# A change to a kernel

A Trainium2 kernel in raw Bass. Each change is traced through the code before it is run; then its result is given, and at the end why.

## The inputs

From the reference program:

~~~python
kernel_name = 'mk_audio_tower_d1_tok_audfeat768_r4_5dee88'
~~~

The reference program's inputs, by name, type and shape:

~~~text
x: float32 [64, 90, 250]
L0_tok_W: float32 [192, 1440]
L0_tok_b: float32 [192]
L0_attn_W_qkv: float32 [192, 576]
L0_attn_b_qkv: float32 [576]
L0_ffn_norm_scale: float32 [192]
L0_ffn_gate_w: float32 [16, 192]
L0_ffn_gate_b: float32 [16]
L0_ffn_mlp1_w: float32 [16, 768, 192]
L0_ffn_mlp1_b: float32 [16, 768]
L0_ffn_mlp2_w: float32 [16, 192, 384]
L0_ffn_mlp2_b: float32 [16, 192]
~~~

## The kernel

This version passes the check below. Parts that the changes do not touch are left out, as marked.

~~~python
from contextlib import ExitStack
import concourse.bass as bass
from concourse import mybir
F32 = mybir.dt.float32
F16 = mybir.dt.float16
I32 = mybir.dt.int32
U32 = mybir.dt.uint32
ALU = mybir.AluOpType
ACT = mybir.ActivationFunctionType
AX = mybir.AxisListType
CLIPS, CHANNELS, PATCH, SEQ = 64, 90, 16, 15
TOKENS = CLIPS * SEQ
TILES = 8
TT = TOKENS // TILES
FEAT = CHANNELS * PATCH
FC = 12
FK = FEAT // FC
H = 192
HC = 2
HK = H // HC
E, K, I = 16, 4, 384
IC = I // 128
SLOTS = 128
SLOT_BITS = 7
MT = TOKENS * K // SLOTS + E - 1
PAIRS = TILES * K
AHEAD = 2
EPS = 1e-5
LIMIT, ALPHA = 7.0, 1.702
SCALE = 1.0 / float(H) ** 0.5
OFF_CLIP = -1.0e30
ROW = H + E
W1E = HC * 2 * I
W2E = IC * H
RING = 3
GATHERS = 4
GROUP = 4
SETTLED = 12
HELD = 4
FIRST = (0, 2, 6, FC)
EARLY = TILES - 2
POOL_EVERY = 3
def audio_tower_kernel(nc, x, tok_w, tok_b, qkv_w, qk_b, v_b, norm_scale, gate_w, gate_b,
                       w1, b1, w2, b2, out):
    ctx = ExitStack()
    with ctx:
        def sb(name, shape, dt=F32):
            return ctx.enter_context(nc.sbuf_tensor(name, shape, dt))
        def sem(name):
            return ctx.enter_context(nc.semaphore(name))
        t_rows = nc.dram_tensor("t_rows", (TOKENS, ROW), F32).ap()
        w1_sb = sb("w1_sb", [128, E * W1E])
        w2_sb = sb("w2_sb", [128, E * W2E])
        tokw = sb("tokw", [128, FC * H])
        tokw_sb = tokw[0:FK, :].rearrange("p (c n) -> p c n", c=FC)
        qkvw = sb("qkvw", [128, HC * (3 * H + 2)])
        qkvw_sb = qkvw[0:HK, :].rearrange("p (c n) -> p c n", c=HC)
        gatew_sb = sb("gatew_sb", [HK, HC, E])
        b2_sb = sb("b2_sb", [E, H])
        tokb_sb = sb("tokb_sb", [TT, H])
        vb_sb = sb("vb_sb", [TT, H])
        qkb_sb = sb("qkb_sb", [HK, 4])
        nscale_sb = sb("nscale_sb", [TT, H])
        gateb_sb = sb("gateb_sb", [TT, E])
        ident = sb("ident", [128, 128])
        clip_mask = sb("clip_mask", [TT, TT])
        before = sb("before", [TT, SLOTS], F16)
        ones = sb("ones", [TT, SLOTS], F16)
        iota_e = sb("iota_e", [TT, E])
        iota_s = sb("iota_s", [TT, SLOTS], F16)
        token_id = sb("token_id", [TT, TILES])
        pad_row = sb("pad_row", [SLOTS, 2])
        lower = sb("lower", [E, TILES, E], F16)
        eps_sb = sb("eps_sb", [TT, 1])
        minus_half = sb("minus_half", [TT, 1])
        uc = sb("uc", [TT, 2, H])
        x_sb = sb("x_sb", [FK, RING * FC * TT])
        h = sb("h", [TT, TILES, H])
        hn_all = sb("hn_all", [128, TILES * H])
        hn = hn_all[0:TT, :].rearrange("p (i n) -> p i n", i=TILES)
        ln2_all = sb("ln2_all", [128, TILES * H])
        ln2 = ln2_all[0:TT, :].rearrange("p (i n) -> p i n", i=TILES)
        bn = sb("bn", [TT, TILES, 6])
        mv = sb("mv", [TT, TILES, 2])
        mv2 = sb("mv2", [TT, TILES, 2])
        var_eps = sb("var_eps", [TT, TILES])
        rstd = sb("rstd", [TT, TILES])
        var2 = sb("var2", [TT, TILES, 2])
        rstd2 = sb("rstd2", [TT, TILES, 2])
        hT = sb("hT", [HK, 2, HC, TT])
        tT = sb("tT", [HK, 2, HC, TT])
        key_all = sb("key_all", [128, 2 * HC * TT])
        key = key_all[0:HK, :].rearrange("p (b m t) -> p b m t", b=2, m=HC)
        fold = sb("fold", [HK, HC, H])
        fold_k = sb("fold_k", [HK, HC])
        fold_q = qkvw_sb[:, :, 3 * H + 1]
        fold_1 = sb("fold_1", [TT, 1])
        int_sb = key_all[:, 0:3 * 160].bitcast(I32).rearrange("p (a n) -> p a n", a=3)
        v = sb("v", [TT, 2, H + 1])
        sm = sb("sm", [TT, TT])
        nmax = sb("nmax", [TT, TILES])
        prob = sb("prob", [TT, TT])
        psums = sb("psums", [TT, TILES])
        rsum = sb("rsum", [TT, TILES])
        probT = sb("probT", [TT, TT])
        logits = sb("logits", [TT, TILES, E])
        top = sb("top", [TT, TILES, 8])
        topi = sb("topi", [TT, TILES, 8], U32)
        topif = sb("topif", [TT, TILES, K])
        nh = TILES * K * E
        hot = tokw[0:TT, 0:nh].rearrange("p (i k e) -> p i k e", i=TILES, k=K)
        prod = tokw[0:TT, nh:2 * nh].rearrange("p (i k e) -> p i k e", i=TILES, k=K)
        hot3 = tokw[0:TT, 0:nh].rearrange("p (c e) -> p c e", e=E)
        prod3 = tokw[0:TT, nh:2 * nh].rearrange("p (c e) -> p c e", e=E)
        mask = sb("mask", [TT, TILES, E], F16)
        dv = sb("dv", [TT, TILES, K])
        ev = sb("ev", [TT, TILES, K])
        es = sb("es", [TT, TILES])
        route = sb("route", [TT, TILES, K])
        comb = sb("comb", [TT, TILES, E])
        comb_prod = qkvw[0:TT, 0:K * TILES * E].rearrange("p (k i e) -> p k i e", k=K, i=TILES)
        combT = sb("combT", [E, TILES, TT])
        cnt_i = tokw[0:E, 2 * nh:2 * nh + 2 * TT].bitcast(I32).rearrange("p (a t) -> p a t", a=2)
        cnt_t = sb("cnt_t", [E, TT], F16)
        cnt_c = sb("cnt_c", [E, 1])
        upto = sb("upto", [E, E], F16)
        iota_c = sb("iota_c", [E, MT])
        ended = sb("ended", [E, MT], F16)
        o = K * TILES * E
        pos_i = qkvw[0:TT, o:o + 3 * PAIRS].bitcast(I32).rearrange("p (a c) -> p a c", a=3)
        pos_lo = qkvw[0:TT, o + 3 * PAIRS:o + 4 * PAIRS]
        pos_hi = qkvw[0:TT, o + 4 * PAIRS:o + 5 * PAIRS].bitcast(F16)[:, 0:PAIRS]
        owner = sb("owner", [1, -(-MT // GROUP) * GROUP], I32)
        pad_now = sb("pad_now", [SLOTS, MT])
        get_row = sb("get_row", [SLOTS, MT], U32)
        put_row = sb("put_row", [SLOTS, MT], U32)
        xg = [hn_all[:, c * ROW:(c + 1) * ROW] for c in range(GATHERS)]
        ysb = [hn_all[:, GATHERS * ROW + c * H:GATHERS * ROW + (c + 1) * H] for c in range(RING)]
        weight = sb("weight", [SLOTS, GATHERS])
        xT = sb("xT", [HK + 1, 2, HC, SLOTS])
        glu, lin, sig, gs = (ln2_all[:, n * I:(n + 1) * I] for n in range(4))
        aT = tokw[:, 2 * nh:2 * nh + 2 * I].rearrange("p (b n) -> p b n", b=2)
        x_ring = x_sb[:, :].rearrange("p (r c t) -> p r c t", r=RING, c=FC)
        half = x_sb[:, :].bitcast(F16)
        nl = PAIRS * SLOTS
        nr = PAIRS * MT
        lo_hot = half[:, 0:nl].rearrange("p (c s) -> p c s", c=PAIRS)
        hi_val = half[:, nl:nl + 2 * nr].rearrange("p (c v m) -> p c v m", c=PAIRS, v=2)
        o = (nl + 2 * nr) // 2
        stage = x_sb[0:HK + 1, 0:2 * W1E].rearrange("p (b c n) -> p b c n", b=2, c=HC)
        landed = x_sb[0:1, o:o + 2 * MT].bitcast(I32).rearrange("p (b m) -> p b m", b=2)
        before_it = x_sb[0:1, o + 2 * MT:o + 2 * (2 * MT + RING)].bitcast(I32).rearrange("p (b m) -> p b m", b=2)
        o += 2 * (2 * MT + RING)
        owned = x_sb[0:1, o:o + MT].bitcast(I32)
        bank = [ctx.enter_context(nc.psum_tensor(f"bank{n}", [128, 512], F32)) for n in range(8)]
        ps_emb = [bank[int(i == 1)][0:TT, 0:H] for i in range(TILES)]
        ps_hT = bank[2][0:HK, 0:HC * TT].rearrange("p (c t) -> p c t", c=HC)
        o = HC * (H + 1)
        ps_fold = bank[3][0:HK, 0:o].rearrange("p (c n) -> p c n", c=HC)
        ps_fold_k = bank[3][0:HK, o:o + HC]
        ps_fold_1 = bank[3][0:TT, o + HC:o + HC + 1]
        ps_key = bank[3][0:HK, 0:HC * TT].rearrange("p (c t) -> p c t", c=HC)
        ps_v = bank[4][0:TT, 0:H + 1]
        ps_s = bank[5][0:TT, 0:TT]
        ps_pT = bank[6][0:TT, 0:TT]
        ps_o = bank[7][0:TT, 0:H]
        late = [bank[int(i < TILES - 1)] for i in range(TILES)]
        ps_tT = [late[i][0:HK, 0:HC * TT].rearrange("p (c t) -> p c t", c=HC) for i in range(TILES)]
        ps_gate = [late[i][0:TT, HC * TT:HC * TT + E] for i in range(TILES)]
        ps_end = bank[7][0:E, 0:1]
        ps_owner = bank[7][0:1, 1:1 + MT]
        ps_rank = bank[4][0:TT, 0:TILES * E]
        ps_cnt = bank[5][0:E, 0:TT]
        ps_rows = bank[6][0:SLOTS, 0:2 * MT]
        ps_cT = [bank[n][0:E, 0:4 * TT].rearrange("p (c t) -> p c t", c=4) for n in (0, 1)]
        ps_b2 = [bank[n][0:TT, 0:2 * H].rearrange("p (c t) -> p c t", c=2) for n in (3, 2, 4, 5)]
        ps_glu = bank[0][:, 0:I]
        ps_lin = bank[1][:, 0:I]
        ps_xT = bank[3][0:HK, 0:HC * SLOTS].rearrange("p (c t) -> p c t", c=HC)
        ps_y = bank[4][:, 0:H]
        s_x = [sem(f"s_x{c}") for c in range(RING)]
        s_first = [sem(f"s_first{n}") for n in range(len(FIRST) - 1)]
        s_small = sem("s_small")
        s_qkvw = sem("s_qkvw")
        s_b1 = sem("s_b1")
        s_w = [sem(f"s_w{e}") for e in range(E)]
        s_ready = sem("s_ready")
        N_SMALL = 5
        s_tokb = sem("s_tokb")
        s_pool = sem("s_pool")
        s_const = sem("s_const")
        s_iotas = sem("s_iotas")
        s_emb = sem("s_emb")
        s_h = sem("s_h")
        s_stat = sem("s_stat")
        s_rstd = sem("s_rstd")
        s_hn = sem("s_hn")
        s_hT = sem("s_hT")
        s_hTc = sem("s_hTc")
        s_fold = sem("s_fold")
        s_foldc = sem("s_foldc")
        s_mask_c = sem("s_mask_c")
        s_key = sem("s_key")
        s_v = sem("s_v")
        s_keyc = sem("s_keyc")
        s_vc = sem("s_vc")
        s_s = sem("s_s")
        s_sm = sem("s_sm")
        s_nmax = sem("s_nmax")
        s_prob = sem("s_prob")
        s_pT = sem("s_pT")
        s_pTc = sem("s_pTc")
        s_o = sem("s_o")
        s_h2 = sem("s_h2")
        s_stat2 = sem("s_stat2")
        s_rstd2 = sem("s_rstd2")
        s_rms = sem("s_rms")
        s_vb = sem("s_vb")
        s_u = sem("s_u")
        s_t = sem("s_t")
        s_trow = sem("s_trow")
        s_tT = sem("s_tT")
        s_tTc = sem("s_tTc")
        s_gate = sem("s_gate")
        s_logit = sem("s_logit")
        s_top = sem("s_top")
        s_topi = sem("s_topi")
        s_rsum = sem("s_rsum")
        s_bn = sem("s_bn")
        s_dve = sem("s_dve")
        s_mask = sem("s_mask")
        s_rank = sem("s_rank")
        s_dv = sem("s_dv")
        s_ev = sem("s_ev")
        s_route = sem("s_route")
        s_comb = sem("s_comb")
        s_cT = sem("s_cT")
        s_cTc = sem("s_cTc")
        s_b2 = sem("s_b2")
        s_b2c = sem("s_b2c")
        s_cntc = sem("s_cntc")
        s_cnt = sem("s_cnt")
        s_end = sem("s_end")
        s_ended = sem("s_ended")
        s_own = sem("s_own")
        s_owner = sem("s_owner")
        s_apart = sem("s_apart")
        s_free = sem("s_free")
        s_uses = sem("s_uses")
        s_pos = sem("s_pos")
        s_hi = sem("s_hi")
        s_hi_val = sem("s_hi_val")
        s_hot = sem("s_hot")
        s_hot_pool = sem("s_hot_pool")
        s_rows = sem("s_rows")
        s_table = sem("s_table")
        s_base = sem("s_base")
        s_got = [sem(f"s_got{c}") for c in range(GATHERS)]
        s_put = [sem(f"s_put{c}") for c in range(RING)]
        s_base_out = sem("s_base_out")
        s_weight = sem("s_weight")
        s_xT = sem("s_xT")
        s_xTc = sem("s_xTc")
        s_glu = sem("s_glu")
        s_gluc = sem("s_gluc")
        s_sig = sem("s_sig")
        s_lin = sem("s_lin")
        s_linc = sem("s_linc")
        s_gs = sem("s_gs")
        s_a = sem("s_a")
        s_here = sem("s_here")
        s_stage_0 = sem("s_stage_0")
        s_stage_1 = sem("s_stage_1")
        s_y = sem("s_y")
        s_yc = sem("s_yc")
        def owners(engine, g):
            n = min(GROUP, MT - GROUP * g)
            _, found = nc.values_load_multi_w_load_instructions(
                owner[0:1, GROUP * g:GROUP * g + n], engines=[engine], min_val=0, max_val=E - 1,
                skip_runtime_bounds_check_because="owner is a count of 0 or more, held to E - 1")
            return found
        block = ctx.enter_context(nc.Block())
        @block.sync
        def _(sp):
            for n in range(len(FIRST) - 1):
                c = slice(FIRST[n], FIRST[n + 1])
                sp.dma_start(tokw_sb[:, c, :], tok_w[:, c, :]).then_inc(s_first[n], 16)
                sp.dma_start(x_ring[:, 0, c], x[0][:, c, :]).then_inc(s_first[n], 16)
            def load_expert(e):
                sp.dma_start(w1_sb[0:HK, e * W1E:(e + 1) * W1E], w1[e]).then_inc(s_w[e], 16)
                sp.dma_start(w2_sb[:, e * W2E:(e + 1) * W2E], w2[e]).then_inc(s_w[e], 16)
            sp.dma_start(tokb_sb[:, :], tok_b.broadcast_to([TT, H])).then_inc(s_tokb, 16)
            sp.dma_start(qkvw_sb[:, :, 0:3 * H + 1], qkv_w).then_inc(s_qkvw, 16)
            sp.dma_start(qkb_sb[:, :], qk_b).then_inc(s_qkvw, 16)
            sp.dma_start(vb_sb[:, :], v_b.broadcast_to([TT, H])).then_inc(s_small, 16)
            for i in range(1, TILES):
                if i >= RING:
                    sp.wait_ge(s_emb, i - RING + 1)
                sp.dma_start(x_ring[:, i % RING], x[i]).then_inc(s_x[i % RING], 16)
                if i == 1:
                    sp.dma_start(nscale_sb[:, :], norm_scale.broadcast_to([TT, H])).then_inc(s_small, 16)
                    sp.dma_start(gateb_sb[:, :], gate_b.broadcast_to([TT, E])).then_inc(s_small, 16)
                    sp.dma_start(gatew_sb[:, :, :], gate_w).then_inc(s_small, 16)
                    sp.dma_start(b2_sb[:, :], b2).then_inc(s_small, 16)
                if i == RING:
                    sp.dma_start(w1_sb[HK:HK + 1, :].rearrange("p (e c n) -> p e c n", e=E, c=HC)[:, :, HC - 1, :],
                                 b1).then_inc(s_b1, 16)
                if i > RING:
                    load_expert(i - RING - 1)
            for e in range(TILES - RING - 1, E):
                if e == E - HELD:
                    sp.wait_ge(s_b2c, 4)
                    sp.dma_start(out[0:TOKENS, :].rearrange("(i p) n -> p i n", p=TT), h[:, :, :]).then_inc(s_base_out, 16)
                load_expert(e)
            for e in range(E):
                sp.wait_ge(s_w[e], 32)
                sp.sem_inc(s_ready, 1)
            sp.wait_ge(s_base_out, 16)
            for c in range(RING):
                sp.wait_ge(s_put[c], 16 * len(range(c, MT, RING)))
        @block.gpsimd
        def _(pool):
            n = 0
            def link(ins):
                nonlocal n
                n += 1
                ins.then_inc(s_pool, 1)
                pool.wait_ge(s_pool, n)
            g = nc.gpsimd
            link(g.memset(eps_sb[:, :], EPS))
            link(g.memset(minus_half[:, :], -0.5))
            link(g.memset(ident[:, :], 0.0))
            g.affine_select(out=ident[:, :], in_=ident[:, :], compare_op=ALU.not_equal, fill=1.0, base=0,
                            pattern=[[-1, 128]], channel_multiplier=1).then_inc(s_const, 1)
            link(g.memset(clip_mask[:, :], 0.0))
            cm = clip_mask[:, :].rearrange("p (b w) -> p b w", w=SEQ)
            link(g.affine_select(out=cm, in_=cm, compare_op=ALU.is_ge, fill=OFF_CLIP, base=0,
                                 pattern=[[-SEQ, TT // SEQ], [0, SEQ]], channel_multiplier=1))
            g.affine_select(out=cm, in_=cm, compare_op=ALU.is_ge, fill=OFF_CLIP, base=SEQ - 1,
                            pattern=[[SEQ, TT // SEQ], [0, SEQ]], channel_multiplier=-1).then_inc(s_const, 1)
            g.memset(ones[:, :], 1.0).then_inc(s_const, 1)
            link(g.memset(before[:, :], 1.0))
            g.affine_select(out=before[:, :], in_=before[:, :], compare_op=ALU.is_ge, fill=0.0, base=-1,
                            pattern=[[1, SLOTS]], channel_multiplier=-1).then_inc(s_const, 1)
            link(g.memset(lower[:, :, :], float(SLOTS)))
            g.affine_select(out=lower[:, :, :], in_=lower[:, :, :], compare_op=ALU.is_ge, fill=0.0, base=-1,
                            pattern=[[0, TILES], [1, E]], channel_multiplier=-1).then_inc(s_const, 1)
            link(g.memset(upto[:, :], 1.0))
            g.affine_select(out=upto[:, :], in_=upto[:, :], compare_op=ALU.is_ge, fill=0.0, base=0,
                            pattern=[[1, E]], channel_multiplier=-1).then_inc(s_const, 1)
            pool.wait_ge(s_const, 6)
            g.memset(xT[HK:HK + 1, :, :, :], 1.0).then_inc(s_const, 1)
            pool.wait_ge(s_const, 7)
            g.iota(int_sb[:, 0, :], pattern=[[1, 160]], base=0, channel_multiplier=0).then_inc(s_iotas, 1)
            g.iota(int_sb[:, 1, 0:TILES], pattern=[[TT, TILES]], base=0, channel_multiplier=1).then_inc(s_iotas, 1)
            g.iota(int_sb[:, 2, 0:1], pattern=[[1, 1]], base=TOKENS, channel_multiplier=1).then_inc(s_iotas, 1)
            def root(i):
                pool.wait_ge(s_stat, i + 1)
                link(g.tensor_tensor(var_eps[:, i:i + 1], mv[:, i, 1:2], eps_sb[:, :], ALU.add))
                g.tensor_tensor(rstd[:, i:i + 1], var_eps[:, i:i + 1], minus_half[:, 0:1], ALU.pow).then_inc(s_rstd, 1)
            def v_bias(i):
                pool.wait_ge(s_hn, i + 1)
                g.tensor_tensor(h[:, i, :], h[:, i, :], vb_sb[:, :], ALU.add).then_inc(s_vb, 1)
            def root2(i):
                pool.wait_ge(s_stat2, i + 1)
                link(g.tensor_scalar(var2[:, i, 1:2], mv2[:, i, 1:2], 1.0 + EPS, EPS * EPS, ALU.mult, ALU.add))
                g.tensor_tensor(rstd2[:, i, 1:2], var2[:, i, 1:2], minus_half[:, 0:1], ALU.pow).then_inc(s_rms, 1)
                link(g.tensor_tensor(var2[:, i, 0:1], mv2[:, i, 1:2], eps_sb[:, :], ALU.add))
                g.tensor_tensor(rstd2[:, i, 0:1], var2[:, i, 0:1], minus_half[:, 0:1], ALU.pow).then_inc(s_rstd2, 1)
            def add_norm2(i):
                pool.wait_ge(s_rstd2, i + 1)
                link(g.tensor_scalar(ln2[:, i, :], h[:, i, :], mv2[:, i, 0:1], rstd2[:, i, 0:1],
                                     ALU.subtract, ALU.mult))
                pool.wait_ge(s_u, i + 1)
                g.tensor_tensor(h[:, i, :], h[:, i, :], ln2[:, i, :], ALU.add).then_inc(s_base, 1)
# ... lines 376 to 402 left out
            def gather(m, slot):
                g.indirect_dma_start(out=xg[slot], out_offset=None, in_=t_rows,
                                     in_offset=bass.IndirectOffsetOnAxis(ap=get_row[:, m:m + 1], axis=0),
                                     ).then_inc(s_got[slot], 16)
# ... lines 407 to 444 left out
            def copy_hT(i):
                act.wait_ge(s_hT, i + 1)
                if i >= 2:
                    act.wait_ge(s_v, i - 1)
                    act.wait_ge(s_s, i - 1)
                a.copy(hT[:, i % 2], ps_hT).then_inc(s_hTc, 1)
            def softmax(i):
                act.wait_ge(s_nmax, i + 1)
                if i >= 1:
                    act.wait_ge(s_pT, i)
                a.activation(prob[:, :], sm[:, :], ACT.Exp, bias=nmax[:, i:i + 1],
                             accum_out=psums[:, i:i + 1]).then_inc(s_prob, 1)
            def copy_pT(i):
                act.wait_ge(s_pT, i + 1)
                if i >= 1:
                    act.wait_ge(s_o, i)
                a.copy(probT[:, :], ps_pT).then_inc(s_pTc, 1)
            def copy_v(i):
                act.wait_ge(s_v, i + 1)
                if i >= 2:
                    act.wait_ge(s_o, i - 1)
                a.copy(v[:, i % 2, :], ps_v).then_inc(s_vc, 1)
            def copy_tT(i):
                act.wait_ge(s_tT, i + 1)
                if i >= 2:
                    act.wait_ge(s_gate, i - 1)
                a.copy(tT[:, i % 2], ps_tT[i]).then_inc(s_tTc, 1)
            def store_t(i):
                act.wait_ge(s_t, i + 1)
                act.dma_start(t_rows[i * TT:(i + 1) * TT, 0:H], hn[:, i, :]).then_inc(s_trow, 16)
# ... lines 475 to 507 left out
            def copy_xT(j):
                act.wait_ge(s_xT, j + 1)
                if j >= 2:
                    act.wait_ge(s_lin, j - 1)
                a.copy(xT[0:HK, j % 2], ps_xT).then_inc(s_xTc, 1)
            def copy_weight(j):
                if j >= GATHERS:
                    act.wait_ge(s_yc, j + 1 - GATHERS)
                slot = j % GATHERS
                a.copy(weight[:, slot:slot + 1], xg[slot][:, bass.ds(experts[j] + H, 1)]).then_inc(s_weight, 1)
            def stage_half(j):
                if j == 0:
                    act.wait_ge(s_rows, 1)
                act.wait_ge(s_here, min(j, SETTLED) + 1)
                if j >= 2:
                    act.wait_ge(s_lin, j - 1)
                if j % GROUP == 0:
                    experts.extend(owners(mybir.EngineType.Activation, j // GROUP))
                a.copy(stage[0:HK, j % 2, 0, :], w1_sb[0:HK, bass.ds(experts[j] * W1E, 2 * I)]).then_inc(s_stage_0, 1)
            def copy_y(j):
                act.wait_ge(s_y, j + 1)
                if j >= RING:
                    act.wait_ge(s_put[j % RING], 16 * (j // RING))
                act.wait_ge(s_weight, j + 1)
                slot = j % GATHERS
                a.activation(ysb[j % RING], ps_y, ACT.Copy, scale=weight[:, slot:slot + 1]).then_inc(s_yc, 1)
# ... lines 534 to 550 left out
        def _(dve):
            d = nc.vector
            n = 0
            def link(ins):
                nonlocal n
                n += 1
                ins.then_inc(s_dve, 1)
                dve.wait_ge(s_dve, n)
            dve.wait_ge(s_iotas, 3)
            d.tensor_copy(iota_e[:, :], int_sb[0:TT, 0, 0:E])
            d.tensor_copy(iota_s[:, :], int_sb[0:TT, 0, 0:SLOTS])
            d.tensor_copy(token_id[:, :], int_sb[0:TT, 1, 0:TILES])
            d.tensor_copy(iota_c[:, :], int_sb[0:E, 0, 0:MT])
# ... lines 564 to 566 left out
            def embed(i):
                dve.wait_ge(s_emb, i + 1)
                d.tensor_tensor(h[:, i, :], ps_emb[i], tokb_sb[:, :], ALU.add).then_inc(s_h, 1)
                dve.wait_ge(s_h, i + 1)
                link(d.bn_stats(bn[:, i, :], h[:, i, :]))
                d.bn_aggr(mv[:, i, :], bn[:, i, :]).then_inc(s_stat, 1)
            def normalise(i):
                dve.wait_ge(s_rstd, i + 1)
                d.tensor_scalar(hn[:, i, :], h[:, i, :], mv[:, i, 0:1], rstd[:, i:i + 1],
                                ALU.subtract, ALU.mult).then_inc(s_hn, 1)
            def scores(i):
                dve.wait_ge(s_s, i + 1)
                dve.wait_ge(s_vc, i + 1)
                if i >= 1:
                    dve.wait_ge(s_prob, i)
                d.scalar_tensor_tensor(out=sm[:, :], in0=ps_s, scalar=v[:, i % 2, H:H + 1], in1=clip_mask[:, :],
                                       op0=ALU.add, op1=ALU.add).then_inc(s_sm, 1)
                if i >= 1:
                    d.reciprocal(rsum[:, i - 1:i], psums[:, i - 1:i]).then_inc(s_rsum, 1)
                dve.wait_ge(s_sm, i + 1)
                d.tensor_reduce(nmax[:, i:i + 1], sm[:, :], AX.X, ALU.max, negate=True).then_inc(s_nmax, 1)
            def copy_key(i):
                dve.wait_ge(s_key, i + 1)
                if i >= 2:
                    dve.wait_ge(s_s, i - 1)
                d.scalar_tensor_tensor(out=key[:, i % 2], in0=ps_key, scalar=SCALE,
                                       in1=fold_k[:, :].unsqueeze(2).to_broadcast([HK, HC, TT]),
                                       op0=ALU.mult, op1=ALU.add).then_inc(s_keyc, 1)
            def add_gate_bias(j):
                dve.wait_ge(s_gate, j + 1)
                dve.wait_ge(s_rms, j + 1)
                d.scalar_tensor_tensor(out=logits[:, j, :], in0=ps_gate[j], scalar=rstd2[:, j, 1:2],
                                       in1=gateb_sb[:, :], op0=ALU.mult, op1=ALU.add).then_inc(s_logit, 1)
            def largest(j):
                dve.wait_ge(s_logit, j + 1)
                d.max(top[:, j, :], logits[:, j, :]).then_inc(s_top, 1)
            def their_experts(j):
                dve.wait_ge(s_top, j + 1)
                d.max_index(topi[:, j, :], top[:, j, :], logits[:, j, :]).then_inc(s_topi, 1)
# ... lines 606 to 625 left out
                d.scalar_tensor_tensor(out=uc[:, i % 2, :], in0=h[:, i, :], scalar=mv2[:, i, 0:1],
                                       in1=nscale_sb[:, :], op0=ALU.subtract, op1=ALU.mult).then_inc(s_u, 1)
            def normalise2(i):
                dve.wait_ge(s_rms, i + 1)
                dve.wait_ge(s_u, i + 1)
                d.tensor_scalar(hn[:, i, :], uc[:, i % 2, :], rstd2[:, i, 1:2], None, ALU.mult).then_inc(s_t, 1)
            for i in range(AHEAD):
                embed(i)
                normalise(i)
            def hots(lo, hi):
                c = slice(K * lo, K * hi)
                link(d.tensor_copy(topif[:, lo:hi, :], topi[:, lo:hi, 0:K]))
                link(d.tensor_tensor(hot3[:, c], topif[:, lo:hi, :].rearrange("p i k -> p (i k)").unsqueeze(2)
                                     .to_broadcast([TT, K * (hi - lo), E]),
                                     iota_e[:, :].unsqueeze(1).to_broadcast([TT, K * (hi - lo), E]), ALU.is_equal))
                with nc.allow_low_precision("counts of 0 and 1 are exact"):
                    d.tensor_reduce(mask[:, lo:hi, :], hot[:, lo:hi, :, :].rearrange("p i k e -> p i e k"), AX.X,
                                    ALU.add).then_inc(s_mask, 1)
            dve.wait_ge(s_const, 2)
            dve.wait_ge(s_small, 16 * N_SMALL)
            dve.wait_ge(s_foldc, 4)
            d.tensor_scalar(clip_mask[:, :], clip_mask[:, :], fold_1[:, :], None, ALU.add).then_inc(s_mask_c, 1)
            dve.wait_ge(s_mask_c, 1)
            for i in range(TILES + 2):
                if 1 <= i <= TILES:
                    scores(i - 1)
                if i >= 2:
                    residual_and_pick(i - 2, i - 4)
                if i + AHEAD < TILES:
                    embed(i + AHEAD)
                if i < TILES:
                    copy_key(i)
                if i == TILES:
                    dve.wait_ge(s_prob, TILES)
                    d.reciprocal(rsum[:, i - 1:i], psums[:, i - 1:i]).then_inc(s_rsum, 1)
                if i == TILES + 1:
                    dve.wait_ge(s_topi, EARLY)
                    hots(0, EARLY)
                if 2 <= i < TILES + 1:
                    normalise2(i - 2)
                if i + AHEAD < TILES:
                    normalise(i + AHEAD)
            normalise2(TILES - 1)
            for step in (add_gate_bias, largest):
                step(TILES - 2)
                step(TILES - 1)
            dve.wait_ge(s_top, TILES)
            d.tensor_tensor(dv[:, :, :], top[:, :, 0:K], top[:, :, 0:1].to_broadcast([TT, TILES, K]),
                            ALU.subtract).then_inc(s_dv, 1)
            their_experts(TILES - 2)
            their_experts(TILES - 1)
            dve.wait_ge(s_topi, TILES)
            hots(EARLY, TILES)
            dve.wait_ge(s_ev, 1)
            link(d.tensor_reduce(es[:, :], ev[:, :, :], AX.X, ALU.add))
            link(d.reciprocal(es[:, :], es[:, :]))
            d.tensor_tensor(route[:, :, :], ev[:, :, :], es[:, :].unsqueeze(2).to_broadcast([TT, TILES, K]),
                            ALU.mult).then_inc(s_route, 1)
            dve.wait_ge(s_cnt, 1)
            link(d.tensor_scalar(cnt_i[:, 0, :], ps_cnt, float(SLOTS - 1), None, ALU.add))
            link(d.tensor_scalar(cnt_i[:, 1, :], cnt_i[:, 0, :], SLOT_BITS, None, ALU.arith_shift_right))
            d.tensor_copy(cnt_t[:, :], cnt_i[:, 1, :]).then_inc(s_cntc, 1)
            dve.wait_ge(s_rank, 1)
            link(d.tensor_tensor(prod, hot, ps_rank.rearrange("p (i e) -> p i e", e=E).unsqueeze(2)
                                 .to_broadcast([TT, TILES, K, E]), ALU.mult))
            with nc.allow_low_precision("whole numbers"):
                link(d.tensor_reduce(pos_i[:, 0, :], prod3, AX.X, ALU.add))
            d.tensor_scalar(pos_i[:, 1, :], pos_i[:, 0, :], SLOTS - 1, None, ALU.bitwise_and)
            link(d.tensor_scalar(pos_i[:, 2, :], pos_i[:, 0, :], SLOT_BITS, None, ALU.arith_shift_right))
            d.tensor_copy(pos_lo, pos_i[:, 1, :]).then_inc(s_pos, 1)
            link(d.tensor_copy(pos_hi, pos_i[:, 2, :]))
            d.tensor_tensor(hi_val[:, :, 1, :], pos_hi.unsqueeze(2).to_broadcast([TT, PAIRS, MT]),
                            iota_s[:, 0:MT].unsqueeze(1).to_broadcast([TT, PAIRS, MT]),
                            ALU.is_equal).then_inc(s_hi, 1)
            dve.wait_ge(s_end, 1)
            link(d.tensor_copy(cnt_c[:, :], ps_end))
            d.tensor_scalar(ended[:, :], iota_c[:, :], cnt_c[:, 0:1], None, ALU.is_ge).then_inc(s_ended, 1)
            for c in [c for c in range(PAIRS) if c % POOL_EVERY < POOL_EVERY - 1]:
                d.tensor_scalar(lo_hot[:, c, :], iota_s[:, :], pos_lo[:, c:c + 1], None,
                                ALU.is_equal).then_inc(s_hot, 1)
            dve.wait_ge(s_own, 1)
            d.tensor_scalar(owner[:, 0:MT], ps_owner, float(E - 1), None, ALU.min).then_inc(s_owner, 1)
            d.tensor_copy(owned[:, :], ps_owner).then_inc(s_owner, 1)
            dve.wait_ge(s_base, TILES)
            for q in range(4):
                dve.wait_ge(s_b2, q + 1)
                d.tensor_tensor(h[:, 2 * q:2 * q + 2, :], h[:, 2 * q:2 * q + 2, :], ps_b2[q],
                                ALU.add).then_inc(s_b2c, 1)
            dve.wait_ge(s_rows, 1)
            d.tensor_copy(get_row[:, :], ps_rows[:, 0:MT]).then_inc(s_table, 1)
            link(d.tensor_scalar(pad_now[:, :], ps_rows[:, MT:2 * MT], pad_row[:, 1:2], pad_row[:, 0:1],
                                 ALU.mult, ALU.add))
            d.tensor_tensor(put_row[:, :], pad_now[:, :], ps_rows[:, 0:MT], ALU.add).then_inc(s_table, 1)
            dve.wait_ge(s_owner, 2)
            for back in (1, 2):
                d.tensor_tensor(landed[:, back - 1, back:MT], owned[:, back:MT], owned[:, 0:MT - back],
                                ALU.not_equal).then_inc(s_apart, 1)
            dve.wait_ge(s_apart, 2)
            dve.wait_ge(s_uses, 2)
            for back in (1, 2):
                ins = d.scalar_tensor_tensor(out=landed[:, back - 1, back:MT], in0=landed[:, back - 1, back:MT],
                                             scalar=16.0, in1=before_it[:, back - 1, 0:MT - back],
                                             op0=ALU.mult, op1=ALU.add)
            ins.then_inc(s_table, 1)
            experts = []
            def stage_half(j):
                dve.wait_ge(s_here, min(j, SETTLED) + 1)
                if j >= 2:
                    dve.wait_ge(s_lin, j - 1)
                if j % GROUP == 0:
                    experts.extend(owners(mybir.EngineType.DVE, j // GROUP))
                d.tensor_copy(stage[:, j % 2, 1, :],
                              w1_sb[0:HK + 1, bass.ds(experts[j] * W1E + 2 * I, 2 * I)]).then_inc(s_stage_1, 1)
            stage_half(0)
            for j in range(MT):
                if j + 1 < MT:
                    stage_half(j + 1)
                dve.wait_ge(s_glu, j + 1)
                if j >= 1:
                    dve.wait_ge(s_sig, j)
                    dve.wait_ge(s_gs, j)
                d.tensor_scalar(glu, ps_glu, LIMIT, None, ALU.min).then_inc(s_gluc, 1)
                dve.wait_ge(s_sig, j + 1)
                if j >= 1:
                    dve.wait_ge(s_a, j)
                d.tensor_tensor(gs, glu, sig, ALU.mult).then_inc(s_gs, 1)
                dve.wait_ge(s_lin, j + 1)
                d.tensor_scalar(lin, ps_lin, LIMIT, -LIMIT, ALU.min, ALU.max).then_inc(s_linc, 1)
                dve.wait_ge(s_linc, j + 1)
                dve.wait_ge(s_gs, j + 1)
                if j >= 2:
                    dve.wait_ge(s_y, j - 1)
                d.scalar_tensor_tensor(out=aT[:, j % 2], in0=lin, scalar=1.0, in1=gs,
                                       op0=ALU.add, op1=ALU.mult).then_inc(s_a, 1)
        @block.tensor
        def _(pe):
            t = nc.tensor
            def turn_h(i):
                pe.wait_ge(s_hn, i + 1)
                if i >= 1:
                    pe.wait_ge(s_hTc, i)
                for c in range(HC):
                    ins = t.transpose(ps_hT[:, c, :], hn[:, i, c * HK:(c + 1) * HK], ident[0:TT, 0:TT])
                ins.then_inc(s_hT, 1)
            def embed(i):
                if i >= 1:
                    pe.wait_ge(s_x[i % RING], 16 * (i // RING + (i % RING > 0)))
                if i >= 2:
                    pe.wait_ge(s_h, i if i > 2 else 1)
                for c in range(FC):
                    if i == 0 and c in FIRST:
                        pe.wait_ge(s_first[FIRST.index(c)], 32)
                    ins = t.matmul(ps_emb[i], x_ring[:, i % RING, c, :], tokw_sb[:, c, :],
                                   start=(c == 0), stop=(c == FC - 1))
                ins.then_inc(s_emb, 1)
            def fold_weights():
                def product(dst, lhs, rhs):
                    for c in range(HC):
                        ins = t.matmul(dst, lhs(c), rhs(c), start=(c == 0), stop=(c == HC - 1))
                    return ins
                for m in range(HC):
                    wq = lambda c: qkvw_sb[:, c, m * HK:(m + 1) * HK]
                    wk = lambda c: qkvw_sb[:, c, H + m * HK:H + (m + 1) * HK]
                    product(ps_fold[:, m, :], wq, lambda c: qkvw_sb[:, c, H:2 * H + 1])
                    product(ps_fold_k[:, m:m + 1], wk, lambda c: qkb_sb[:, c:c + 1])
                product(ps_fold_1, lambda c: qkb_sb[:, c:c + 1].to_broadcast([HK, TT]),
                        lambda c: qkb_sb[:, HC + c:HC + c + 1]).then_inc(s_fold, 1)
            def keys(i):
                pe.wait_ge(s_hTc, i + 1)
                if i == 0:
                    pe.wait_ge(s_foldc, 4)
                if i >= 1:
                    pe.wait_ge(s_keyc, i)
                for m in range(HC):
                    for c in range(HC):
                        ins = t.matmul(ps_key[:, m, :], fold[:, c, m * HK:(m + 1) * HK], hT[:, i % 2, c, :],
                                       start=(c == 0), stop=(c == HC - 1))
                ins.then_inc(s_key, 1)
            def value(i):
                if i >= 1:
                    pe.wait_ge(s_vc, i)
                for c in range(HC):
                    ins = t.matmul(ps_v, hT[:, i % 2, c, :], qkvw_sb[:, c, 2 * H + 1:3 * H + 2],
                                   start=(c == 0), stop=(c == HC - 1))
                ins.then_inc(s_v, 1)
            def score(i):
                pe.wait_ge(s_keyc, i + 1)
                if i >= 1:
                    pe.wait_ge(s_sm, i)
                for c in range(HC):
                    ins = t.matmul(ps_s, key[:, i % 2, c, :], hT[:, i % 2, c, :],
                                   start=(c == 0), stop=(c == HC - 1))
                ins.then_inc(s_s, 1)
            def turn_p(i):
                pe.wait_ge(s_prob, i + 1)
                if i >= 1:
                    pe.wait_ge(s_pTc, i)
                t.transpose(ps_pT, prob[:, :], ident[0:TT, 0:TT]).then_inc(s_pT, 1)
            def context(i):
                pe.wait_ge(s_pTc, i + 1)
                pe.wait_ge(s_vc, i + 1)
                if i >= 1:
                    pe.wait_ge(s_h2, i)
                t.matmul(ps_o, probT[:, :], v[:, i % 2, 0:H], start=True, stop=True).then_inc(s_o, 1)
            def turn_t(i):
                pe.wait_ge(s_u, i + 1)
                if 1 <= i < TILES - 1:
                    pe.wait_ge(s_logit, i)
                if i == TILES - 1:
                    pe.wait_ge(s_h, TILES)
                for c in range(HC):
                    ins = t.transpose(ps_tT[i][:, c, :], uc[:, i % 2, c * HK:(c + 1) * HK], ident[0:TT, 0:TT])
                ins.then_inc(s_tT, 1)
            def gate(i):
                pe.wait_ge(s_tTc, i + 1)
                for c in range(HC):
                    ins = t.matmul(ps_gate[i], tT[:, i % 2, c, :], gatew_sb[:, c, :],
                                   start=(c == 0), stop=(c == HC - 1))
                ins.then_inc(s_gate, 1)
            def count(lo, hi):
                for i in range(lo, hi):
                    ins = t.matmul(ps_cnt, mask[:, i, :], ones[:, 0:TT], start=(i == 0), stop=(i == TILES - 1))
                return ins
            embed(0)
            pe.wait_ge(s_qkvw, 32)
            fold_weights()
            pe.wait_ge(s_const, 7)
            turn_h(0)
            embed(1)
            pe.wait_ge(s_small, 16 * N_SMALL)
            for i in range(TILES + 2):
                if 1 <= i <= TILES:
                    score(i - 1)
                if i + AHEAD < TILES:
                    embed(i + AHEAD)
                if i < TILES:
                    keys(i)
                if 1 <= i <= TILES:
                    turn_p(i - 1)
                if i >= 3:
                    turn_t(i - 3)
                if i < TILES:
                    value(i)
                if 1 <= i <= TILES:
                    context(i - 1)
                if i + 1 < TILES:
                    turn_h(i + 1)
                if i == TILES + 1:
                    turn_t(TILES - 1)
                if i >= 3:
                    gate(i - 3)
            gate(TILES - 1)
            pe.wait_ge(s_mask, 1)
            count(0, EARLY)
            pe.wait_ge(s_mask, 2)
            count(EARLY, TILES).then_inc(s_cnt, 1)
            m2 = mask[:, :, :].rearrange("p i e -> p (i e)")
            t.matmul(ps_rank, before[:, 0:TT], m2, start=True, stop=False)
            for s in range(1, TILES):
                t.matmul(ps_rank[:, s * E:TILES * E], ones[:, 0:TT], m2[:, 0:(TILES - s) * E],
                         start=False, stop=False)
            pe.wait_ge(s_cntc, 1)
            t.matmul(ps_rank, cnt_t[:, :], lower[:, :, :].rearrange("p i e -> p (i e)"),
                     start=False, stop=True).then_inc(s_rank, 1)
            t.matmul(ps_end, upto[:, :], cnt_t[:, 0:1], start=True, stop=True).then_inc(s_end, 1)
            pe.wait_ge(s_comb, 1)
            pe.wait_ge(s_logit, TILES)
            for n in range(2):
                for i in range(4):
                    ins = t.transpose(ps_cT[n][:, i, :], comb[:, 4 * n + i, :], ident[0:TT, 0:TT])
                ins.then_inc(s_cT, 1)
            def bias2(q):
                pe.wait_ge(s_cTc, q // 2 + 1)
                for i in range(2):
                    ins = t.matmul(ps_b2[q][:, i, :], combT[:, 2 * q + i, :], b2_sb[:, :],
                                   start=True, stop=True)
                ins.then_inc(s_b2, 1)
            bias2(0)
            bias2(1)
            pe.wait_ge(s_ended, 1)
            t.matmul(ps_owner, ones[0:E, 0:1], ended[:, :], start=True, stop=True).then_inc(s_own, 1)
            pe.wait_ge(s_pos, 1)
            for q in range(2, 4):
                bias2(q)
            for c in range(PAIRS):
                if c % K == 0:
                    by_pool = (c + K) // POOL_EVERY
                    pe.wait_ge(s_hot, c + K - by_pool)
                    pe.wait_ge(s_hot_pool, by_pool)
                    pe.wait_ge(s_hi_val, c // K + 1)
                ins = t.matmul(ps_rows, lo_hot[:, c, :], hi_val[:, c, :, :],
                               start=(c == 0), stop=(c == PAIRS - 1))
            ins.then_inc(s_rows, 1)
            pe.wait_ge(s_b1, 16)
            experts = []
            def turn_x(j):
                pe.wait_ge(s_got[j % GATHERS], 16 * (j // GATHERS + 1))
                for c in range(HC):
                    ins = t.transpose(ps_xT[:, c, :], xg[j % GATHERS][:, c * HK:(c + 1) * HK], ident[:, :])
                ins.then_inc(s_xT, 1)
            def here(j):
                if j < SETTLED:
                    pe.wait_ge(s_ready, pe.value_load(owner[0:1, j:j + 1], min_val=0, max_val=E - 1) + 1)
                if j == SETTLED:
                    pe.wait_ge(s_ready, E)
                if j <= SETTLED:
                    pe.sem_inc(s_here, 1)
            def up(j, part, dst):
                for m in range(IC):
                    for c in range(HC):
                        rows = HK + (c == HC - 1)
                        o = part * I + m * 128
                        ins = t.matmul(dst[:, m * SLOTS:(m + 1) * SLOTS], stage[0:rows, j % 2, c, o:o + 128],
                                       xT[0:rows, j % 2, c, :], start=(c == 0), stop=(c == HC - 1))
                return ins
            def down(j):
                pe.wait_ge(s_a, j + 1)
                if j >= 1:
                    pe.wait_ge(s_yc, j)
                for c in range(IC):
                    ins = t.matmul(ps_y, aT[:, j % 2, c * SLOTS:(c + 1) * SLOTS], w2_sb[:, bass.ds(experts[j] * W2E + c * H, H)],
                                   start=(c == 0), stop=(c == IC - 1))
                ins.then_inc(s_y, 1)
            pe.wait_ge(s_owner, 1)
            here(0)
            here(1)
            pe.wait_ge(s_b2c, 1)
            turn_x(0)
            experts.extend(owners(mybir.EngineType.PE, 0))
            for j in range(MT):
                if j + 2 < MT:
                    here(j + 2)
                pe.wait_ge(s_stage_0, j + 1)
                pe.wait_ge(s_stage_1, j + 1)
                pe.wait_ge(s_xTc, j + 1)
                if j >= 1:
                    pe.wait_ge(s_gluc, j)
                up(j, 0, ps_glu).then_inc(s_glu, 1)
                if j + 1 < MT:
                    if (j + 1) % GROUP == 0:
                        experts.extend(owners(mybir.EngineType.PE, (j + 1) // GROUP))
                    if j == 0:
                        pe.wait_ge(s_b2c, 4)
                    turn_x(j + 1)
                if j >= 1:
                    pe.wait_ge(s_linc, j)
                up(j, 1, ps_lin).then_inc(s_lin, 1)
                if j >= 1:
                    down(j - 1)
            down(MT - 1)
def kernel(**inputs):
    import numpy as np
    import concourse.bacc as bacc
    from concourse.bass_utils import run_bass_kernel_spmd
    a = {k: np.asarray(v) for k, v in inputs.items()}
    x = a["x"][:, :, :SEQ * PATCH].reshape(TILES, CLIPS // TILES, CHANNELS, SEQ, PATCH)
    x = x.transpose(0, 2, 4, 1, 3).reshape(TILES, FC, FK, TT).transpose(0, 2, 1, 3)
    w1 = a["L0_ffn_mlp1_w"].reshape(E, I, 2, HC, HK).transpose(0, 4, 3, 2, 1).reshape(E, HK, W1E)
    b1 = a["L0_ffn_mlp1_b"].reshape(E, I, 2).transpose(0, 2, 1).reshape(1, E, 2 * I)
    w2 = a["L0_ffn_mlp2_w"].reshape(E, H, IC, 128).transpose(0, 3, 2, 1).reshape(E, 128, W2E)
    w = a["L0_attn_W_qkv"]
    arrays = {
        "x": x,
        "tok_w": a["L0_tok_W"].reshape(H, FC, FK).transpose(2, 1, 0),
        "tok_b": a["L0_tok_b"].reshape(1, H),
        "qkv_w": np.concatenate([w[:, 0:H].T.reshape(HC, HK, H), w[:, H:2 * H].T.reshape(HC, HK, H),
                                 a["L0_attn_b_qkv"][H:2 * H].reshape(HC, HK, 1),
                                 w[:, 2 * H:].reshape(HC, HK, H)], axis=2).transpose(1, 0, 2),
        "qk_b": a["L0_attn_b_qkv"][:2 * H].reshape(4, HK).transpose(1, 0),
        "v_b": a["L0_attn_b_qkv"][2 * H:].reshape(1, H),
        "norm_scale": a["L0_ffn_norm_scale"].reshape(1, H),
        "gate_w": a["L0_ffn_gate_w"].reshape(E, HC, HK).transpose(2, 1, 0),
        "gate_b": a["L0_ffn_gate_b"].reshape(1, E),
        "w1": w1,
        "b1": b1,
        "w2": w2,
        "b2": a["L0_ffn_mlp2_b"],
    }
    arrays = {f"in_{k}": np.ascontiguousarray(v) for k, v in arrays.items()}
    nc = bacc.Bacc("TRN2", target_bir_lowering=False, num_devices=1)
    args = [nc.dram_tensor(k, v.shape, mybir.dt.from_np(v.dtype), kind="ExternalInput").ap()
            for k, v in arrays.items()]
    out = nc.dram_tensor("out", (TOKENS + SLOTS, H), F32, kind="ExternalOutput").ap()
    audio_tower_kernel(nc, *args, out)
    r = run_bass_kernel_spmd(nc, [arrays], core_ids=[0])
    return r.results[0]["out"][:TOKENS].reshape(CLIPS, SEQ, H)
~~~

## The check

Each version is built for the chip and then run in the instruction-level simulator with its race detector on. The run must end, and the outputs must be finite and agree with the reference within bounds. A version can fail by a data race, a semaphore race, a deadlock, NaN or inf, wrong values, a read of memory that it has not written, or a refusal by the build. The simulator fills memory that was never written with NaN and refuses most reads of bytes that still belong to an earlier tile.

## Change 1, to the kernel above

~~~diff
--- before.py
+++ after.py
@@ -38,6 +38,7 @@
 SETTLED = 12
 HELD = 4
 FIRST = (0, 2, 6, FC)
+FILL = (5, 5, 9)
 EARLY = TILES - 2
 POOL_EVERY = 3
 def audio_tower_kernel(nc, x, tok_w, tok_b, qkv_w, qk_b, v_b, norm_scale, gate_w, gate_b,
@@ -760,6 +761,9 @@
         @block.tensor
         def _(pe):
             t = nc.tensor
+            def keep_busy(n, free):
+                for _ in range(n):
+                    t.matmul(free[:, 0:128], ident[:, :], ident[:, :], start=True, stop=True)
             def turn_h(i):
                 pe.wait_ge(s_hn, i + 1)
                 if i >= 1:
@@ -774,6 +778,7 @@
                     pe.wait_ge(s_h, i if i > 2 else 1)
                 for c in range(FC):
                     if i == 0 and c in FIRST:
+                        keep_busy(FILL[FIRST.index(c)], bank[6])
                         pe.wait_ge(s_first[FIRST.index(c)], 32)
                     ins = t.matmul(ps_emb[i], x_ring[:, i % RING, c, :], tokw_sb[:, c, :],
                                    start=(c == 0), stop=(c == FC - 1))
@@ -846,6 +851,7 @@
                 for i in range(lo, hi):
                     ins = t.matmul(ps_cnt, mask[:, i, :], ones[:, 0:TT], start=(i == 0), stop=(i == TILES - 1))
                 return ins
+            pe.wait_ge(s_const, 1)
             embed(0)
             pe.wait_ge(s_qkvw, 32)
             fold_weights()
@@ -877,6 +883,7 @@
             gate(TILES - 1)
             pe.wait_ge(s_mask, 1)
             count(0, EARLY)
+            keep_busy(8, bank[2])
             pe.wait_ge(s_mask, 2)
             count(EARLY, TILES).then_inc(s_cnt, 1)
             m2 = mask[:, :, :].rearrange("p i e -> p (i e)")
@@ -888,6 +895,7 @@
             t.matmul(ps_rank, cnt_t[:, :], lower[:, :, :].rearrange("p i e -> p (i e)"),
                      start=False, stop=True).then_inc(s_rank, 1)
             t.matmul(ps_end, upto[:, :], cnt_t[:, 0:1], start=True, stop=True).then_inc(s_end, 1)
+            keep_busy(6, bank[2])
             pe.wait_ge(s_comb, 1)
             pe.wait_ge(s_logit, TILES)
             for n in range(2):
@@ -913,6 +921,8 @@
                     pe.wait_ge(s_hot, c + K - by_pool)
                     pe.wait_ge(s_hot_pool, by_pool)
                     pe.wait_ge(s_hi_val, c // K + 1)
+                    if c > 0:
+                        keep_busy(1, bank[1])
                 ins = t.matmul(ps_rows, lo_hot[:, c, :], hi_val[:, c, :, :],
                                start=(c == 0), stop=(c == PAIRS - 1))
             ins.then_inc(s_rows, 1)
@@ -949,6 +959,7 @@
             pe.wait_ge(s_owner, 1)
             here(0)
             here(1)
+            keep_busy(14, bank[1])
             pe.wait_ge(s_b2c, 1)
             turn_x(0)
             experts.extend(owners(mybir.EngineType.PE, 0))
~~~

### Trace

1. Hunks in order.
 - `FILL = (5, 5, 9)`: host constant.
 - `keep_busy(n, free)`: n matmuls, `ident` by `ident`, into columns 0 to 127 of a bank, 128 partitions, start and stop both true, no semaphore.
 - `embed`: for i == 0 and c in `FIRST`, fill on bank 6 before the `s_first` wait.
 - `pe.wait_ge(s_const, 1)` before `embed(0)`.
 - 8 fills on bank 2 between the two `count` calls.
 - 6 on bank 2 after `ps_end`.
 - 1 on bank 1 in the `ps_rows` loop, at c % 4 == 0 and c > 0.
 - 14 on bank 1 after `here(1)`.

2. Operands. `ident` is SBUF [128, 128] fp32, so K = 128, M = 128, N = 128. The output is 512 bytes per partition, inside one 2 KiB bank. `FIRST = (0, 2, 6, 12)` and c runs 0 to 11, so the index is 0, 1 or 2 and `FILL` has three entries. The operands are legal.

3. Is `ident` complete at the first fill? Pool runs `link(g.memset(ident...))`, then `affine_select(...).then_inc(s_const, 1)`, the first increment of `s_const`. The second comes from the second `clip_mask` select, behind two linked instructions. Could that one meet the wait for 1 first? Each Pool core takes instructions in FIFO order and an instruction is complete when all eight cores are done, so the later one cannot complete earlier. Value 1 therefore means `ident` is written. No printed line writes `ident` again.

4. Can the new wait block? Before that increment Pool waits only on `s_pool`, fed by its own memsets. PE is not upstream of it, so there is no cycle.

5. Bank 6, fills 5, 5 and 9 at c = 0, 2, 6. `ps_emb[0]` is in bank 0, with its group open across the fills at c = 2 and 6. The Trainium skill's PSUM page limits a start matmul's bit clearing to its own bank and written quadrants, so bank 0 keeps its partial sum. Bank 6 next holds `ps_pT`; `copy_pT(0)` waits `s_pT` of 1, which PE raises after the fills and after the transpose overwrites [0:120, 0:120]. Later `ps_rows` opens with start at c == 0. No stale fill value is read.

6. Bank 2 after `count(0, EARLY)`. It held `ps_hT`, read by `a.copy(hT[:, i % 2], ps_hT).then_inc(s_hTc, 1)`. Has the last copy, i = 7, finished? `keys(7)` executes `pe.wait_ge(s_hTc, 8)` earlier on the PE queue, so yes. The next tenant is `ps_b2[1]`, written by `bias2(1)`, which follows both bank 2 groups of fills. DVE reads it only after `s_b2` reaches 2. Nothing reads bank 2 during the fills.

7. Does the first bank 2 fill disturb the counts? `ps_cnt` lives in bank 5, with start only at i == 0; tiles 6 and 7 accumulate after the fills. Bank 2 clearing leaves bank 5 alone. The second fill comes after `ps_rank` (bank 4) has stopped and `ps_end` (bank 7) is issued. The increments stay attached to the original matmuls, since `count` returns its own `ins`.

8. Bank 1 in the rows loop: c = 4, 8, ..., 28, seven fills. Former tenants:
 - `ps_emb[1]`: DVE's read raises `s_h`, waited for in `embed(2)`.
 - `ps_tT` and `ps_gate` for i = 0 to 6: `gate(i)` waits `s_tTc` of i + 1, and `pe.wait_ge(s_logit, TILES)` covers DVE's gate reads.
 - `ps_cT[1]`: its transposes are followed by a copy into `combT`.

 Is that copy finished? `bias2(2)` and `bias2(3)` wait `s_cTc` of 2 before the loop, and read `combT` columns 4 to 7, which come from `ps_cT[1]`. The copying lines are left out; the printed use requires that 2 mean the second half has been copied.

9. `ps_rows` accumulates in bank 6 while the fills write bank 1. At c = 4 the fill clears bits in bank 1 only, and `ins` is reassigned by the rows matmul, so `s_rows` still rides on c = 31. DVE at this time may read `ps_b2` in banks 3, 2, 4 and 5, or `ps_owner` in bank 7; bank 1 is not among them.

10. The 14 fills after `here(1)`. Bank 1's next tenant is `ps_lin`, written by `up(0, 1, ps_lin)` later on the same queue. That group starts with start true for each 128-column slice, and DVE waits `s_lin` of 1. MATMULs start and complete in program order per the Trainium skill's TensorE page, and all of these row tiles begin at row 0. Order between fill and `up` holds.

11. Progress: fills wait on nothing and signal nothing, so every existing wait keeps its count. They only delay PE, and no increment is shifted.

12. Weighing. No fault was found. The riskiest access is the rows-loop fill on bank 1 over `ps_cT[1]`; it is closed by `pe.wait_ge(s_cTc, q // 2 + 1)` in `bias2(2)`, subject to the unseen copy. Forecast: the outputs are unchanged and the check passes.

Verdict before the run: it passes the check (chance of passing: 94 in 100).

### Result

The version passed the check. It also gave the right result on a Trainium2 chip.

## Why change 1 passed

A near version failed with a data race:

~~~text
PsumBankConflict: PSUM bank conflict (core 0): DVE READ(bank7) and the earlier PE WRITE(bank7) both use PSUM bank 7, partitions 0-31, and nothing orders them: the earlier instruction is PE instruction #285 and engine DVE is only synchronized with PE instructions through #279.
Prior Instruction I-5132 :  PE Matmult out=[dt.float32@bank7_set+384:[[512, 128], [1, 128]]] in=[dt.float32@ident_set:[[128, 128], [1, 128]], dt.float32@ident_set:[[128, 128], [1, 128]]] start_tensor_calc=True stop_tensor_calc=True tile_size=(128, 128) tile_position=(0, 0) 
[cut]
~~~

From that version to this one:

~~~diff
--- before.py
+++ after.py
@@ -176,5 +176,4 @@
         ps_cT = [bank[n][0:E, 0:4 * TT].rearrange("p (c t) -> p c t", c=4) for n in (0, 1)]
         ps_b2 = [bank[n][0:TT, 0:2 * H].rearrange("p (c t) -> p c t", c=2) for n in (3, 2, 4, 5)]
-        ps_busy = bank[7][:, 384:384 + SLOTS]
         ps_glu = bank[0][:, 0:I]
         ps_lin = bank[1][:, 0:I]
@@ -763,7 +762,7 @@
         def _(pe):
             t = nc.tensor
-            def keep_busy(n):
+            def keep_busy(n, free):
                 for _ in range(n):
-                    t.matmul(ps_busy, ident[:, :], ident[:, :], start=True, stop=True)
+                    t.matmul(free[:, 0:128], ident[:, :], ident[:, :], start=True, stop=True)
             def turn_h(i):
                 pe.wait_ge(s_hn, i + 1)
@@ -780,5 +779,5 @@
                 for c in range(FC):
                     if i == 0 and c in FIRST:
-                        keep_busy(FILL[FIRST.index(c)])
+                        keep_busy(FILL[FIRST.index(c)], bank[6])
                         pe.wait_ge(s_first[FIRST.index(c)], 32)
                     ins = t.matmul(ps_emb[i], x_ring[:, i % RING, c, :], tokw_sb[:, c, :],
@@ -885,5 +884,5 @@
             pe.wait_ge(s_mask, 1)
             count(0, EARLY)
-            keep_busy(8)
+            keep_busy(8, bank[2])
             pe.wait_ge(s_mask, 2)
             count(EARLY, TILES).then_inc(s_cnt, 1)
@@ -897,5 +896,5 @@
                      start=False, stop=True).then_inc(s_rank, 1)
             t.matmul(ps_end, upto[:, :], cnt_t[:, 0:1], start=True, stop=True).then_inc(s_end, 1)
-            keep_busy(6)
+            keep_busy(6, bank[2])
             pe.wait_ge(s_comb, 1)
             pe.wait_ge(s_logit, TILES)
@@ -924,5 +923,5 @@
                     pe.wait_ge(s_hi_val, c // K + 1)
                     if c > 0:
-                        keep_busy(1)
+                        keep_busy(1, bank[1])
                 ins = t.matmul(ps_rows, lo_hot[:, c, :], hi_val[:, c, :, :],
                                start=(c == 0), stop=(c == PAIRS - 1))
@@ -961,5 +960,5 @@
             here(0)
             here(1)
-            keep_busy(14)
+            keep_busy(14, bank[1])
             pe.wait_ge(s_b2c, 1)
             turn_x(0)
~~~

The place easiest to break is just after `t.matmul(ps_end, ...).then_inc(s_end, 1)`. DVE then runs `dve.wait_ge(s_end, 1)` and `link(d.tensor_copy(cnt_c[:, :], ps_end))`, a read of bank 7 at partitions 0 to 15. The added fills follow `ps_end` on PE and raise no semaphore, so DVE's wait orders none of them. What keeps this right is `keep_busy(6, bank[2])`. Bank 2's last reader, the `ps_hT` copy, was already waited for by `keys(7)`, and its next tenant, `ps_b2[1]`, is written later on the same queue.

The near version wrote the fills to `ps_busy = bank[7][:, 384:384 + SLOTS]`. Its columns are disjoint from `ps_end`, but the bank and quadrant are the same. The message names a PE write at `bank7_set+384` as instruction #285, with DVE synchronized through #279. The gap is 6, the count of `keep_busy(6)`, so the DVE read is likely the `ps_end` copy; the message does not print that instruction.

The rule, from the PSUM skill page and the message: two engines on one bank and 32-partition quadrant must be ordered, whatever the columns. The page says a collision raises an error on the chip and can spoil reads. The near version on a chip: not run.

The trace in hindsight. The forecast was right. Steps 6 and 7 decide it: bank 2 has no live reader during the fills beside `ps_end`, though neither step names DVE's `ps_end` read as the danger.

Step 8 is false at "DVE's read raises `s_h`, waited for in `embed(2)`". With `i if i > 2 else 1`, `embed(2)` waits for 1, which covers only `ps_emb[0]`. `embed(3)` waits for 3, which covers `ps_emb[1]`. The bank is still free by the rows loop.

Step 8 also rested on the left-out copies behind `s_cTc`. The pass settles that doubt for the simulator's checks; the right result on the chip agrees.

To carry over. When filler matmuls without a semaphore are added after a signalled matmul, check that their PSUM bank and quadrants have no reader still running, since the earlier signal does not order the fills. Disjoint columns of that bank are not enough.
